# A change to a kernel

A Trainium2 kernel in raw Bass. Each change is traced through the code before it is run; then its result is given, and at the end why.

## The inputs

From the reference program:

~~~python
kernel_name = 'mk_adj_resnorm_d2_adj_r2_6cdda7'
~~~

The reference program's inputs, by name, type and shape:

~~~text
x: float32 [16, 512, 128]
adj: float32 [16, 512, 512]
L0_gnn_W: float32 [128, 128]
L0_gnn_b: float32 [128]
L1_gnn_w_se: float32 [3, 128]
L1_gnn_b_se: float32 [3]
L1_gnn_conv1_w: float32 [128, 128, 1]
L1_gnn_bn1_g: float32 [128]
L1_gnn_bn1_b: float32 [128]
L1_gnn_bn1_m: float32 [128]
L1_gnn_bn1_v: float32 [128]
L1_gnn_conv2_w: float32 [128, 128, 17]
L1_gnn_bn2_g: float32 [128]
L1_gnn_bn2_b: float32 [128]
L1_gnn_bn2_m: float32 [128]
L1_gnn_bn2_v: float32 [128]
L1_gnn_w_msg: float32 [128, 128]
L1_gnn_b_msg: float32 [128]
L1_gnn_w_ih: float32 [384, 256]
L1_gnn_b_ih: float32 [384]
L1_gnn_w_hh: float32 [384, 128]
L1_gnn_b_hh: float32 [384]
~~~

## The kernel

This version passes the check below. Parts that the changes do not touch are left out, as marked.

~~~python
from contextlib import ExitStack
import concourse.bass as bass
from concourse import mybir
FP32 = mybir.dt.float32
FP32R = mybir.dt.float32r
ACT = mybir.ActivationFunctionType
ALU = mybir.AluOpType
G, N, D, TAPS, SE = 16, 512, 128, 17, 3
P = 128
NB = N // P
PAIRS = G // 2
HALO = TAPS // 2
TAP_GROUPS = -(-TAPS // 3)
PRODUCTS = (TAP_GROUPS,) * 3 + (TAPS // 3,)
PADDED = N + 2 * HALO + 2
WIN = N + 2 * HALO
EPS = 1e-5
COLUMNS = {"wmsgT": D, "wseT": SE, "coef": 8, "bih": 3, "bhh": 3, "bn": 8}
DIST_ROWS = 8 * SE
def distance_factors():
    import numpy as np
    hi, lo, minus = (1, 0, 0), (-1, 1, 0), (0, 0, -1)
    twice = lambda f: tuple(2 * x for x in f)
    kinds = [(0, hi, twice(hi)), (0, lo, twice(hi)), (0, hi, twice(lo)), (0, lo, twice(lo)),
             (1, hi, minus), (1, lo, minus), (1, minus, hi), (1, minus, lo)]
    f = np.zeros((P, 8), np.float32)
    for i, (square, moving, stationary) in enumerate(kinds):
        f[SE * i:SE * (i + 1)] = (square, 1 - square) + moving + stationary
    return f
def after(pair, slot):
    return pair * 2 + (slot + 1)
def loaded(pair):
    return (pair + 1) * 16
def of_pair(pair, step, steps):
    return pair * steps + (step + 1)
def gnn_kernel(nc, t, out):
    ctx = ExitStack()
    with ctx:
        def sb(name, shape, dt=FP32):
            return ctx.enter_context(nc.sbuf_tensor(name, shape, dt))
        def sem(name):
            return ctx.enter_context(nc.semaphore(name))
# ... lines 43 to 63 left out
        def two(name, shape, dt=FP32):
            return [sb(f"{name}{s}", shape, dt) for s in range(2)]
        adjT = two("adjT", [P, NB, N])
        adjN = sb("adjN", [P, NB, N])
        xT = two("xT", [P, N])
        xN = two("xN", [P, NB, D])
        deg = two("deg", [P, NB])
        dinv = two("dinv", [P, NB])
        yd = outN = two("yd", [P, NB, D])
# ... lines 73 to 79 left out
        x1l_pair = [sb(f"x1l_{par}", [P, 2, N], FP32R) for par in range(2)]
        x1T = [[v[:, s] for s in range(2)] for v in x1T_pair]
        x1h = [[v[:, s] for s in range(2)] for v in x1h_pair]
        x1l = [[v[:, s] for s in range(2)] for v in x1l_pair]
        hT = two("hT", [P, PADDED])
        diff2, sum1, diff1 = two("diff2", [P, WIN]), two("sum1", [P, WIN]), two("diff1", [P, WIN])
# ... lines 86 to 93 left out
        em = [em_both[:, s] for s in range(2)]
        gc_pair = sb("gc", [P, 2, N])
        gc = xcT = [gc_pair[:, s] for s in range(2)]
        xch, xcl = two("xch", [P, N], FP32R), two("xcl", [P, N], FP32R)
        nmh, nml = dR, dL
        gate_tiles = sb("gate_tiles", [P, 3, 2, N])
        tr = tr1 = q1 = q2 = nT = e3 = [gate_tiles[:, 0, s] for s in range(2)]
        tz = [gate_tiles[:, 1, s] for s in range(2)]
        e1 = e2 = y1 = [gate_tiles[:, 2, s] for s in range(2)]
        early = em_both[:].rearrange("p s b n -> p (s b n)")
        w2 = early[:, 0:3 * TAP_GROUPS * D].rearrange("p (k o) -> p k o", o=D)
        at = 3 * TAP_GROUPS * D
        w2_plus = early[:, at:at + TAP_GROUPS * D].rearrange("p (k o) -> p k o", o=D)
        early = gate_tiles[:].rearrange("p a s n -> p (a s n)")
        staged = early[:, 0:10 * D]
        wih = early[:, 0:6 * D].rearrange("p (k o) -> p k o", k=2)
        whh, w1 = early[:, 6 * D:9 * D], early[:, 9 * D:10 * D]
        w2_minus = early[:, 10 * D:16 * D].rearrange("p (k o) -> p k o", o=D)
        ps = ctx.enter_context(nc.psum_tensor("ps", [P, 8, N], FP32))
        X1_BANK, MSG_BANK, Y1_BANK, ADJ_BANK, Y_BANK = (4, 5), (4, 5), (6, 3), (4, 5), (4, 5)
        CONV1_BANK, EMBED_BANK, GATHER_BANK = 6, 7, (6, 7)
        GATE_R, GATE_Z, GATE_HN, GATE_IN = range(4)
        def bank(i):
            return ps[:, i, :]
        first_in, columns_in, staged_in, taps_in = sem("first_in"), sem("columns_in"), sem("staged_in"), sem("taps_in")
        b0_in, bmsg_in, bse_in = sem("b0_in"), sem("bmsg_in"), sem("bse_in")
        wse_ok, taps_step, w_hi, w_lo = sem("wse_ok"), sem("taps_step"), sem("w_hi"), sem("w_lo")
        fold_ok, fold_step = sem("fold_ok"), sem("fold_step")
        half_ok, fold_var, fold_pow = sem("half_ok"), sem("fold_var"), sem("fold_pow")
        halo_ok, bse_zero, tap_zero = sem("halo_ok"), sem("bse_zero"), sem("tap_zero")
        adjN_in = sem("adjN_in")
        adjT_in = [sem(f"adjT_in{s}") for s in range(2)]
        xT_in = [sem(f"xT_in{s}") for s in range(2)]
        xN_in = [sem(f"xN_in{s}") for s in range(2)]
        out_stored = [sem(f"out_stored{s}") for s in range(2)]
        deg_ok, deg1_ok, dinv_ok, y_mm, yd_ok, l0_mm, z1_ok, z2_ok, z3_ok, y0_ok = (sem(x) for x in (
            "deg_ok deg1_ok dinv_ok y_mm yd_ok l0_mm z1_ok z2_ok z3_ok y0_ok").split())
        mv_ok, var_ok, rstd_ok, shift_ok, x1N_ok = (sem(x) for x in "mv_ok var_ok rstd_ok shift_ok x1N_ok".split())
        x1_mm, x1T_ok, x1h_ok, x1l_ok, c1_mm, h_ok, s_mm, sqr_ok, slin_ok, msg_mm, mb_ok, msg_ok = (sem(x) for x in (
            "x1_mm x1T_ok x1h_ok x1l_ok c1_mm h_ok s_mm sqr_ok slin_ok msg_mm mb_ok msg_ok").split())
        diff2_ok, diff2h_ok, diff2l_ok, sum1_ok, sum1h_ok, sum1l_ok, diff1_ok, diff1h_ok, diff1l_ok = (sem(x) for x in (
            "diff2_ok diff2h_ok diff2l_ok sum1_ok sum1h_ok sum1l_ok diff1_ok diff1h_ok diff1l_ok").split())
        su_ok, suh_ok, suR_ok, suL_ok, dR_ok, dL_ok, dist_mm, exp_ok, em_ok, nm_mm, nmh_ok, nml_ok = (sem(x) for x in (
            "su_ok suh_ok suR_ok suL_ok dR_ok dL_ok dist_mm exp_ok em_ok nm_mm nmh_ok nml_ok").split())
        c2_mm, gc_step, xch_ok, xc_ok, xcl_ok = (sem(x) for x in "c2_mm gc_step xch_ok xc_ok xcl_ok".split())
        r_mm, z_mm, hn_mm, in_mm, tr_ok, tz_ok, tr1_ok, q1_ok, q2_ok, n_ok, e1_ok, e2_ok, e3_ok, y1_ok, y1_mm = (
            sem(x) for x in "r_mm z_mm hn_mm in_mm tr_ok tz_ok tr1_ok q1_ok q2_ok n_ok e1_ok e2_ok e3_ok y1_ok y1_mm".split())
        mv1_ok, var1_ok, rstd1_ok, shift1_ok, out_ok = (sem(x) for x in "mv1_ok var1_ok rstd1_ok shift1_ok out_ok".split())
        w2_halves = [[v[:, sum(PRODUCTS[:i]):sum(PRODUCTS[:i + 1]), :] for v in (w2h, w2l)] for i in range(4)]
        weight_halves = [
            ((w1h[:], w1l[:]), w1, 1.0), ((wseh[:], wsel[:]), wse_rep[:], 1.0),
            (w2_halves[0], w2[:, 0::3, :], 1.0), (w2_halves[1], w2_plus, 0.5), (w2_halves[2], w2_minus, 0.5),
            (w2_halves[3], w2[:, 2:TAPS:3, :], -1.0),
            ((wihh[:], wihl[:]), wih, 1.0), ((whhh[:], whhl[:]), whh, 1.0)]
        X1_WEIGHTS, GATE_WEIGHTS = 2, len(weight_halves)
        block = ctx.enter_context(nc.Block())
        def pair_loop(eng, body):
            body(0, 0, first=True)
            with eng.Fori(1, PAIRS - 2, 2) as pair:
                body(pair, 1)
                body(pair + 1, 0)
            body(PAIRS - 1, 1, last=True)
        @block.sync
        def _(sync):
            def load_features(pair, s, reuse):
                g = bass.ds(pair * 2 + s, 1)
                if reuse:
                    sync.wait_ge(y_mm, after(pair - 1, s))
                sync.dma_start(xT[s][:], t["xT"][g].rearrange("a p n -> p (a n)")).then_inc(xT_in[s], 16)
            def load_nodes(pair, s, reuse):
                g = bass.ds(pair * 2 + s, 1)
                if reuse:
                    sync.wait_ge(y0_ok, after(pair - 1, s))
                sync.dma_start(xN[s][:], t["xN"][g].rearrange("a (b p) n -> p (a b) n", p=P)).then_inc(xN_in[s], 16)
            def load_degrees(pair, s, reuse):
                if reuse:
                    sync.wait_ge(deg_ok, pair * 2 + s)
                sync.dma_start(adjN[:], t["adjN"][bass.ds(pair * 2 + s, 1)].rearrange("a (b p) n -> p (a b) n", p=P)).then_inc(adjN_in, 16)
            def load_edges(pair, s, reuse):
                if reuse:
                    sync.wait_ge(em_ok, after(pair - 1, s))
                sync.dma_start(adjT[s][:], t["adjT"][bass.ds(pair * 2 + s, 1)].rearrange("a (b p) n -> p (a b) n", p=P)).then_inc(adjT_in[s], 16)
            def store(pair, s):
                sync.wait_ge(out_ok, after(pair, s))
                sync.dma_start(out[bass.ds(pair * 2 + s, 1)].rearrange("a (b p) d -> p (a b) d", p=P), outN[s][:]).then_inc(out_stored[s], 16)
            def body(pair, par, first=False, last=False):
                if not last:
                    load_degrees(pair + 1, 0, True)
                    for s in range(2):
                        load_features(pair + 1, s, True)
                        load_nodes(pair + 1, s, True)
                    load_degrees(pair + 1, 1, True)
                if not first:
                    store(pair - 1, 0)
                    store(pair - 1, 1)
                if not last:
                    load_edges(pair + 1, 0, True)
                    load_edges(pair + 1, 1, True)
            sync.dma_start(first_weights[:], t["first_weights"]).then_inc(first_in, 16)
            load_degrees(0, 0, False)
            load_features(0, 0, False)
            load_edges(0, 0, False)
            load_features(0, 1, False)
            load_degrees(0, 1, True)
            sync.dma_start(columns[:], t["columns"]).then_inc(columns_in, 16)
            sync.dma_start(b0_rep[:], t["b0"].partition_broadcast(P)).then_inc(b0_in, 16)
            load_nodes(0, 0, False)
            load_edges(0, 1, False)
            sync.dma_start(staged, t["staged"]).then_inc(staged_in, 16)
            sync.wait_ge(bse_zero, 1)
            sync.dma_start(bse_col[0:DIST_ROWS, :], t["bse"]).then_inc(bse_in, 16)
            load_nodes(0, 1, False)
            sync.dma_start(w2[:, 0:TAPS, :], t["w2T"]).then_inc(taps_in, 16)
            sync.dma_start(bmsg_rep[:], t["bmsg"].partition_broadcast(P)).then_inc(bmsg_in, 16)
            pair_loop(sync, body)
            for s in range(2):
                store(PAIRS - 1, s)
            for s in range(2):
                sync.wait_ge(out_stored[s], 16 * PAIRS)
        @block.tensor
        def _(pe):
            def split3(o, wh, wl, parts, start, stop):
                nc.tensor.matmul(o, wh, parts[0], start=start, stop=False)
                nc.tensor.matmul(o, wh, parts[1], start=False, stop=False)
                return nc.tensor.matmul(o, wl, parts[0], start=False, stop=stop)
            def first_layer_in(pair, s):
                pe.wait_ge(xT_in[s], loaded(pair))
                for b in range(NB):
                    mm = nc.tensor.matmul(bank(Y_BANK[s])[:, b * D:(b + 1) * D], xT[s][:, b * P:(b + 1) * P], w0T,
                                          start=True, stop=True)
                mm.then_inc(y_mm, 1)
            def first_layer_adj(pair, s):
                pe.wait_ge(adjT_in[s], loaded(pair))
                pe.wait_ge(yd_ok, after(pair, s))
                for nb in range(NB):
                    for mb in range(NB):
                        mm = nc.tensor.matmul(bank(ADJ_BANK[s])[:, nb * D:(nb + 1) * D], adjT[s][:, mb, nb * P:(nb + 1) * P],
                                              yd[s][:, mb, :], start=mb == 0, stop=mb == NB - 1)
                mm.then_inc(l0_mm, 1)
            def transpose_x1(pair, s):
                pe.wait_ge(x1N_ok, after(pair, s))
                for b in range(NB):
                    mm = nc.tensor.transpose(bank(X1_BANK[s])[:, b * P:(b + 1) * P], x1N[s][:, b, :], ident)
                mm.then_inc(x1_mm, 1)
            def x1_products(pair, par, s, first):
                xs = (x1h[par][s], x1l[par][s])
                pe.wait_ge(x1h_ok, after(pair, s))
                pe.wait_ge(x1l_ok, after(pair, s))
                if s == 0 and not first:
                    pe.wait_ge(nml_ok, after(pair - 1, 1))
# ... lines 244 to 251 left out
            def messages(pair, par, s):
                pe.wait_ge(x1T_ok, after(pair, s))
                for b in range(NB):
                    mm = nc.tensor.matmul(bank(MSG_BANK[s])[:, b * D:(b + 1) * D], x1T[par][s][:, b * P:(b + 1) * P], wmsgT,
                                          start=True, stop=True)
                mm.then_inc(msg_mm, 1)
# ... lines 258 to 292 left out
            def gather(pair, s):
                pe.wait_ge(em_ok, after(pair, s))
                pe.wait_ge(msg_ok, after(pair, s))
                for b in range(NB):
                    mm = nc.tensor.matmul(bank(GATHER_BANK[s]), msg[s][:, b, :], em[s][:, b, :], start=b == 0, stop=b == NB - 1)
                mm.then_inc(nm_mm, 1)
            def cols(g):
                return slice(g * D, (g + 1) * D)
            def gate(pair, par, s, g):
                if g == GATE_R:
                    pe.wait_ge(xch_ok, after(pair, s))
                    pe.wait_ge(xcl_ok, after(pair, s))
                    pe.wait_ge(nmh_ok, after(pair, s))
                    pe.wait_ge(nml_ok, after(pair, s))
                if s == 1:
                    pe.wait_ge((tr_ok, tz_ok)[g], after(pair, 0))
                split3(bank(g), whhh[:, cols(g)], whhl[:, cols(g)], (x1h[par][s], x1l[par][s]), True, False)
                split3(bank(g), wihh[:, 0, cols(g)], wihl[:, 0, cols(g)], (xch[s][:], xcl[s][:]), False, False)
                split3(bank(g), wihh[:, 1, cols(g)], wihl[:, 1, cols(g)], (nmh[s][:], nml[s][:]), False, True).then_inc((r_mm, z_mm)[g], 1)
            def gates_n(pair, par, s):
                if s == 1:
                    pe.wait_ge(q1_ok, after(pair, 0))
                split3(bank(GATE_HN), whhh[:, cols(2)], whhl[:, cols(2)], (x1h[par][s], x1l[par][s]), True, True).then_inc(hn_mm, 1)
                if s == 1:
                    pe.wait_ge(q2_ok, after(pair, 0))
                split3(bank(GATE_IN), wihh[:, 0, cols(2)], wihl[:, 0, cols(2)], (xch[s][:], xcl[s][:]), True, False)
                split3(bank(GATE_IN), wihh[:, 1, cols(2)], wihl[:, 1, cols(2)], (nmh[s][:], nml[s][:]), False, True).then_inc(in_mm, 1)
            def transpose_y1(pair, s):
                pe.wait_ge(y1_ok, after(pair, s))
                for b in range(NB):
                    mm = nc.tensor.transpose(bank(Y1_BANK[s])[:, b * P:(b + 1) * P], y1[s][:, b * P:(b + 1) * P], ident)
                mm.then_inc(y1_mm, 1)
# ... lines 325 to 359 left out
                gate(pair, par, 1, GATE_Z)
                gates_n(pair, par, 1)
                if not last:
                    pe.wait_ge(h_ok, after(pair + 1, 1))
                else:
                    pe.wait_ge(nml_ok, after(pair, 1))
                transpose_y1(pair, 0)
            pe.wait_ge(first_in, 16)
            for s in range(2):
                first_layer_in(0, s)
                first_layer_adj(0, s)
            transpose_x1(0, 0)
            pe.wait_ge(w_hi, X1_WEIGHTS)
            pe.wait_ge(w_lo, X1_WEIGHTS)
            pe.wait_ge(columns_in, 16)
            x1_products(0, 0, 0, True)
            transpose_x1(0, 1)
            messages(0, 0, 0)
            x1_products(0, 0, 1, True)
            messages(0, 0, 1)
            pair_loop(pe, body)
            transpose_y1(PAIRS - 1, 1)
        @block.scalar
        def _(act):
            def scaled_blocks(out_, src, rs, sh):
                for b in range(NB):
                    i = nc.scalar.activation(out_[:, b, :], src[:, b, :], ACT.Identity, bias=sh[:, b:b + 1], scale=rs[:, b:b + 1])
                return i
            def degree(pair, s):
                act.wait_ge(adjN_in, (pair * 2 + (s + 1)) * 16)
                for b in range(NB):
                    i = nc.scalar.activation(adjN[:, b, :], adjN[:, b, :], ACT.Copy, accum_out=deg[s][:, b:b + 1])
                i.then_inc(deg_ok, 1)
            def weights_hi(start, stop):
                for dst, src, factor in weight_halves[start:stop]:
                    nc.scalar.activation(dst[0], src, ACT.Copy, scale=factor).then_inc(w_hi, 1)
            def x1_norm(pair, s):
                act.wait_ge(shift_ok, after(pair, s))
                scaled_blocks(x1N[s], y0[s], rstd[s], shift[s]).then_inc(x1N_ok, 1)
            def x1_out(pair, par, s, reuse):
                act.wait_ge(x1_mm, after(pair, s))
                if reuse:
                    act.wait_ge(y1_ok, after(pair - 2, s))
                nc.scalar.activation(x1T[par][s], bank(X1_BANK[s]), ACT.Copy).then_inc(x1T_ok, 1)
                nc.scalar.activation(x1h[par][s], bank(X1_BANK[s]), ACT.Copy).then_inc(x1h_ok, 1)
            def conv1_out(pair, s, first):
                act.wait_ge(c1_mm, after(pair, s))
                if not first:
                    act.wait_ge(sum1_ok, after(pair - 1, s))
                    act.wait_ge(diff1_ok, after(pair - 1, s))
                    act.wait_ge(diff2_ok, after(pair - 1, s))
                nc.scalar.activation(hT[s][:, HALO:HALO + N], bank(CONV1_BANK), ACT.Relu, bias=bn_fac[:, 1:2],
                                     scale=bn_fac[:, 0:1]).then_inc(h_ok, 1)
            def window_hi(pair, s, src, dst, src_ok, dst_ok, first):
                act.wait_ge(src_ok, after(pair, s))
                if not first:
                    act.wait_ge(c2_mm, of_pair(pair - 1, 3, 4))
                nc.scalar.activation(dst[:, s].rearrange("p e i -> p i e"), src.rearrange("p (i e) -> p i e", e=2),
                                     ACT.Copy).then_inc(dst_ok, 1)
            def embed_out(pair, s, first):
                act.wait_ge(s_mm, after(pair, s))
                if not first:
                    act.wait_ge(dL_ok, after(pair - 1, s))
                nc.scalar.activation(sqr[s][:], bank(EMBED_BANK), ACT.Square, bias=bse_col[:, 0:1]).then_inc(sqr_ok, 1)
                nc.scalar.activation(slin[s][:], bank(EMBED_BANK), ACT.Identity, bias=bse_lin[:, 0:1], scale=coef[:, 1:2]).then_inc(slin_ok, 1)
            def message_out(pair, s):
                act.wait_ge(mb_ok, after(pair, s))
                nc.scalar.activation(msg[s][:], mb_[s][:], ACT.Relu).then_inc(msg_ok, 1)
            def out_norm(pair, s, last):
                act.wait_ge(shift1_ok, after(pair, s))
                if last:
                    act.wait_ge(out_stored[s], loaded(pair - 1))
                else:
                    act.wait_ge(z1_ok, after(pair + 1, s))
                scaled_blocks(outN[s], bank(Y1_BANK[s]).rearrange("p (b d) -> p b d", b=NB), rstd1[s], shift1[s]).then_inc(out_ok, 1)
            def exps(pair, s, first):
                act.wait_ge(dist_mm, after(pair, s))
                if not first:
                    act.wait_ge(nm_mm, after(pair - 1, s))
                nc.scalar.activation(em[s].rearrange("p a b -> p (a b)"), ps[:, 4:8, :].rearrange("p a b -> p (a b)"),
                                     ACT.Exp).then_inc(exp_ok, 1)
            def conv2_out(pair, s, first):
                act.wait_ge(gc_step, of_pair(pair, 5, 6))
                if not first:
                    act.wait_ge(in_mm, after(pair - 1, s))
                nc.scalar.activation(xch[s][:], gc[s], ACT.Relu, bias=bn_fac[:, 3:4]).then_inc(xch_ok, 1)
                nc.scalar.activation(xcT[s], gc[s], ACT.Relu, bias=bn_fac[:, 3:4]).then_inc(xc_ok, 1)
            def gather_out(pair, s):
                act.wait_ge(nm_mm, after(pair, s))
                nc.scalar.activation(nmh[s][:], bank(GATHER_BANK[s]), ACT.Copy).then_inc(nmh_ok, 1)
            def gate_r_out(pair, s, first):
                act.wait_ge(r_mm, after(pair, s))
                if not first:
                    act.wait_ge(y1_ok, after(pair - 1, s))
                nc.scalar.activation(tr[s], bank(GATE_R), ACT.Tanh, bias=gbias[:, 0:1], scale=0.5).then_inc(tr_ok, 1)
            def gate_z_out(pair, s):
                act.wait_ge(z_mm, after(pair, s))
                nc.scalar.activation(tz[s], bank(GATE_Z), ACT.Tanh, bias=gbias[:, 1:2], scale=0.5).then_inc(tz_ok, 1)
            def new_state(pair, s):
                act.wait_ge(q2_ok, after(pair, s))
                nc.scalar.activation(nT[s], q2[s], ACT.Tanh, bias=bih[:, 2:3]).then_inc(n_ok, 1)
            def body(pair, par, first=False, last=False):
                if not last:
                    degree(pair + 1, 0)
                if not first:
                    out_norm(pair - 1, 0, False)
# ... lines 466 to 470 left out
                if not last:
                    degree(pair + 1, 1)
                conv2_out(pair, 0, first)
                conv2_out(pair, 1, first)
                gather_out(pair, 0)
                if not last:
                    x1_norm(pair + 1, 0)
                gather_out(pair, 1)
                gate_r_out(pair, 0, first)
                gate_z_out(pair, 0)
                if not last:
                    x1_out(pair + 1, 1 - par, 0, not first)
                    x1_norm(pair + 1, 1)
                new_state(pair, 0)
                if not last:
                    conv1_out(pair + 1, 0, False)
                    x1_out(pair + 1, 1 - par, 1, not first)
                    embed_out(pair + 1, 0, False)
                    window_hi(pair + 1, 0, diff2[0][:], diff2h, diff2_ok, diff2h_ok, False)
                gate_r_out(pair, 1, first)
                if not last:
                    conv1_out(pair + 1, 1, False)
                    embed_out(pair + 1, 1, False)
                    window_hi(pair + 1, 1, diff2[1][:], diff2h, diff2_ok, diff2h_ok, False)
                    message_out(pair + 1, 0)
                gate_z_out(pair, 1)
                if not last:
                    window_hi(pair + 1, 0, sum1[0][:], sum1h, sum1_ok, sum1h_ok, False)
                    window_hi(pair + 1, 0, diff1[0][:], diff1h, diff1_ok, diff1h_ok, False)
                    window_hi(pair + 1, 1, sum1[1][:], sum1h, sum1_ok, sum1h_ok, False)
                    window_hi(pair + 1, 1, diff1[1][:], diff1h, diff1_ok, diff1h_ok, False)
                new_state(pair, 1)
            degree(0, 0)
            degree(0, 1)
            act.wait_ge(staged_in, 16)
            act.wait_ge(wse_ok, 1)
            weights_hi(0, X1_WEIGHTS)
            x1_norm(0, 0)
            x1_out(0, 0, 0, False)
            x1_norm(0, 1)
            act.wait_ge(fold_ok, 1)
            act.wait_ge(halo_ok, 2)
            act.wait_ge(bse_in, 16)
            conv1_out(0, 0, True)
            embed_out(0, 0, True)
            x1_out(0, 0, 1, False)
            act.wait_ge(taps_in, 16)
            act.wait_ge(tap_zero, 1)
            weights_hi(X1_WEIGHTS, X1_WEIGHTS + 1)
            window_hi(0, 0, diff2[0][:], diff2h, diff2_ok, diff2h_ok, True)
            conv1_out(0, 1, True)
            embed_out(0, 1, True)
            window_hi(0, 1, diff2[1][:], diff2h, diff2_ok, diff2h_ok, True)
            message_out(0, 0)
            act.wait_ge(taps_step, 3)
            weights_hi(X1_WEIGHTS + 1, X1_WEIGHTS + 3)
            for s in range(2):
                window_hi(0, s, sum1[s][:], sum1h, sum1_ok, sum1h_ok, True)
                window_hi(0, s, diff1[s][:], diff1h, diff1_ok, diff1h_ok, True)
            weights_hi(X1_WEIGHTS + 3, GATE_WEIGHTS)
            pair_loop(act, body)
            for s in range(2):
                out_norm(PAIRS - 1, s, True)
        @block.vector
        def _(dve):
            def blocks(x):
                return x.rearrange("p (b d) -> p b d", b=NB)
            def norm(pair, s, src, m, st, rs, sh, mv_ok, var_ok, rstd_ok, shift_ok):
                for b in range(NB):
                    nc.vector.bn_stats(st[s][:, b, :], src[:, b, :])
                dve.drain()
                for b in range(NB):
                    i = nc.vector.bn_aggr(m[s][:, b, :], st[s][:, b, :])
                i.then_inc(mv_ok, 1)
                dve.wait_ge(mv_ok, after(pair, s))
                nc.vector.tensor_scalar(rs[s][:], m[s][:, :, 1], EPS, None, ALU.add).then_inc(var_ok, 1)
            def norm_shift(pair, s, m, rs, sh, rstd_ok, shift_ok):
                dve.wait_ge(rstd_ok, after(pair, s))
                nc.vector.scalar_tensor_tensor(sh[s][:], m[s][:, :, 0], -1.0, rs[s][:], ALU.mult, ALU.mult).then_inc(shift_ok, 1)
            def degree(pair, s):
                dve.wait_ge(deg_ok, after(pair, s))
                nc.vector.tensor_scalar(deg[s][:], deg[s][:], 1.0, None, ALU.add).then_inc(deg1_ok, 1)
            def scale_in(pair, s, reuse):
                dve.wait_ge(dinv_ok, after(pair, s))
                dve.wait_ge(y_mm, after(pair, s))
                if reuse:
                    dve.wait_ge(out_stored[s], loaded(pair - 2))
                nc.vector.tensor_tensor(yd[s][:], blocks(bank(Y_BANK[s])), dinv[s][:].unsqueeze(2).to_broadcast([P, NB, D]),
                                        ALU.mult).then_inc(yd_ok, 1)
            def first_layer_out(pair, s):
                dve.wait_ge(l0_mm, after(pair, s))
                nc.vector.tensor_tensor(z1[s][:], blocks(bank(ADJ_BANK[s])), yd[s][:], ALU.add).then_inc(z1_ok, 1)
            def first_layer_sum(pair, s):
                dve.wait_ge(z3_ok, after(pair, s))
                dve.wait_ge(xN_in[s], loaded(pair))
                nc.vector.scalar_tensor_tensor(y0[s][:].rearrange("p b d -> p (b d)"), z3[s][:].rearrange("p b d -> p (b d)"), 0.0,
                                               xN[s][:].rearrange("p b d -> p (b d)"), ALU.max, ALU.add).then_inc(y0_ok, 1)
            def first_layer_norm(pair, s):
                dve.wait_ge(y0_ok, after(pair, s))
                norm(pair, s, y0[s], mv, stats, rstd, shift, mv_ok, var_ok, rstd_ok, shift_ok)
            def x1_lo(pair, par, s):
                dve.wait_ge(x1h_ok, after(pair, s))
                dve.wait_ge(x1T_ok, after(pair, s))
                nc.vector.tensor_tensor(x1l[par][s], x1T[par][s], x1h[par][s].bitcast(FP32), ALU.subtract).then_inc(x1l_ok, 1)
            def window_diff2(pair, s):
                dve.wait_ge(h_ok, after(pair, s))
                nc.vector.tensor_tensor(diff2[s][:], hT[s][:, 0:WIN], hT[s][:, 2:WIN + 2], ALU.subtract).then_inc(diff2_ok, 1)
            def window_lo(pair, s, src, hi, lo, hi_ok, lo_ok):
                dve.wait_ge(hi_ok, after(pair, s))
                nc.vector.tensor_tensor(lo[:, s].rearrange("p e i -> p i e"), src.rearrange("p (i e) -> p i e", e=2),
                                        hi[:, s].bitcast(FP32).rearrange("p e i -> p i e"), ALU.subtract).then_inc(lo_ok, 1)
            def dist_rows(pair, s):
                dve.wait_ge(sqr_ok, after(pair, s))
                dve.wait_ge(slin_ok, after(pair, s))
                nc.vector.scalar_tensor_tensor(su[s][:], sqr[s][:], coef[:, 0:1], slin[s][:], ALU.mult, ALU.add).then_inc(su_ok, 1)
                dve.wait_ge(su_ok, after(pair, s))
                nc.vector.tensor_copy(suh[:], su[s][:]).then_inc(suh_ok, 1)
                nc.vector.tensor_scalar(suR[s][:], su[s][:], coef[:, 3:4], coef[:, 4:5], ALU.mult, ALU.add).then_inc(suR_ok, 1)
                nc.vector.tensor_scalar(suL[s][:], su[s][:], coef[:, 6:7], coef[:, 7:8], ALU.mult, ALU.add).then_inc(suL_ok, 1)
            def dist_operands(pair, s):
                dve.wait_ge(suh_ok, after(pair, s))
                dve.wait_ge(suR_ok, after(pair, s))
                nc.vector.scalar_tensor_tensor(dR[s][:], suh[:].bitcast(FP32), coef[:, 2:3], suR[s][:], ALU.mult, ALU.add).then_inc(dR_ok, 1)
                dve.wait_ge(suL_ok, after(pair, s))
                nc.vector.scalar_tensor_tensor(dL[s][:], suh[:].bitcast(FP32), coef[:, 5:6], suL[s][:], ALU.mult, ALU.add).then_inc(dL_ok, 1)
            def message_out(pair, s, first):
                dve.wait_ge(msg_mm, after(pair, s))
                if not first:
                    dve.wait_ge(nm_mm, after(pair - 1, s))
                nc.vector.tensor_tensor(mb_[s][:], blocks(bank(MSG_BANK[s])), bmsg_rep[:].unsqueeze(1).to_broadcast([P, NB, D]),
                                        ALU.add).then_inc(mb_ok, 1)
            def mask(pair, s):
                dve.wait_ge(exp_ok, after(pair, s))
                nc.vector.tensor_tensor(em[s], em[s], adjT[s][:], ALU.mult).then_inc(em_ok, 1)
            def half(v, odd):
                return v.rearrange("p s (t e) -> p s t e", e=2)[:, :, :, odd]
            def combine(pair, par, step, first):
                product, odd, factor, before = ((1, 0, bn_fac[:, 2:3], None), (1, 1, bn_fac[:, 2:3], None), (2, 0, bn_fac[:, 2:3], 0),
                                                (2, 1, bn_minus[:], 1), (0, 0, bn_fac[:, 2:3], 2), (3, 1, bn_fac[:, 2:3], 3))[step]
                dve.wait_ge(c2_mm, of_pair(pair, product, 4))
                if before is not None:
                    dve.wait_ge(gc_step, of_pair(pair, before, 6))
                elif step == 0 and not first:
                    dve.wait_ge(xcl_ok, after(pair - 1, 1))
                added = x1T_pair[par][:] if before is None else gc_pair[:]
                nc.vector.scalar_tensor_tensor(half(gc_pair[:], odd), bank(product).rearrange("p (s t) -> p s t", s=2), factor,
                                               half(added, odd), ALU.mult, ALU.add).then_inc(gc_step, 1)
            def xc_lo(pair, s):
                dve.wait_ge(xc_ok, after(pair, s))
                dve.wait_ge(xch_ok, after(pair, s))
                nc.vector.tensor_tensor(xcl[s][:], xcT[s], xch[s][:].bitcast(FP32), ALU.subtract).then_inc(xcl_ok, 1)
            def nm_lo(pair, s):
                dve.wait_ge(nmh_ok, after(pair, s))
                nc.vector.tensor_tensor(nml[s][:], bank(GATHER_BANK[s]), nmh[s][:].bitcast(FP32), ALU.subtract).then_inc(nml_ok, 1)
            def gate_r_out(pair, s):
                dve.wait_ge(tr_ok, after(pair, s))
                nc.vector.tensor_scalar(tr1[s], tr[s], 1.0, 0.5, ALU.add, ALU.mult).then_inc(tr1_ok, 1)
            def new_state_in(pair, s):
                dve.wait_ge(tr1_ok, after(pair, s))
                dve.wait_ge(hn_mm, after(pair, s))
                nc.vector.scalar_tensor_tensor(q1[s], bank(GATE_HN), bhh[:, 2:3], tr1[s], ALU.add, ALU.mult).then_inc(q1_ok, 1)
                dve.wait_ge(q1_ok, after(pair, s))
                dve.wait_ge(in_mm, after(pair, s))
                nc.vector.tensor_tensor(q2[s], bank(GATE_IN), q1[s], ALU.add).then_inc(q2_ok, 1)
            def state_out(pair, s):
                dve.wait_ge(e1_ok, after(pair, s))
                nc.vector.scalar_tensor_tensor(e2[s], tz[s], 1.0, e1[s], ALU.add, ALU.mult).then_inc(e2_ok, 1)
                dve.wait_ge(e2_ok, after(pair, s))
                dve.wait_ge(e3_ok, after(pair, s))
                nc.vector.scalar_tensor_tensor(y1[s], e2[s], 0.5, e3[s], ALU.mult, ALU.add).then_inc(y1_ok, 1)
            def second_norm(pair, s):
                dve.wait_ge(y1_mm, after(pair, s))
                norm(pair, s, blocks(bank(Y1_BANK[s])), mv1, stats1, rstd1, shift1, mv1_ok, var1_ok, rstd1_ok, shift1_ok)
            def second_shift(pair, s):
                norm_shift(pair, s, mv1, rstd1, shift1, rstd1_ok, shift1_ok)
            def first_shift(pair, s):
                norm_shift(pair, s, mv, rstd, shift, rstd_ok, shift_ok)
            def body(pair, par, first=False, last=False):
                if not first:
                    second_norm(pair - 1, 0)
                dist_operands(pair, 0)
                if not first:
                    second_shift(pair - 1, 0)
                    state_out(pair - 1, 1)
                message_out(pair, 1, first)
                dist_rows(pair, 1)
                if not first:
                    second_norm(pair - 1, 1)
                dist_operands(pair, 1)
                if not first:
                    second_shift(pair - 1, 1)
                combine(pair, par, 0, first)
                combine(pair, par, 1, first)
                if not last:
                    degree(pair + 1, 0)
                mask(pair, 0)
                combine(pair, par, 2, first)
                combine(pair, par, 3, first)
                combine(pair, par, 4, first)
                mask(pair, 1)
                combine(pair, par, 5, first)
                if not last:
                    scale_in(pair + 1, 0, not first)
                    degree(pair + 1, 1)
                xc_lo(pair, 0)
                xc_lo(pair, 1)
                if not last:
                    scale_in(pair + 1, 1, not first)
                nm_lo(pair, 0)
                if not last:
                    first_layer_out(pair + 1, 0)
                    first_layer_sum(pair + 1, 0)
                    first_layer_out(pair + 1, 1)
                    first_layer_norm(pair + 1, 0)
                    first_shift(pair + 1, 0)
                nm_lo(pair, 1)
                if not last:
                    first_layer_sum(pair + 1, 1)
                    first_layer_norm(pair + 1, 1)
                gate_r_out(pair, 0)
                if not last:
                    x1_lo(pair + 1, 1 - par, 0)
                    first_shift(pair + 1, 1)
                new_state_in(pair, 0)
                if not last:
                    x1_lo(pair + 1, 1 - par, 1)
                    window_diff2(pair + 1, 0)
                state_out(pair, 0)
                if not last:
                    message_out(pair + 1, 0, False)
                    window_lo(pair + 1, 0, diff2[0][:], diff2h, diff2l, diff2h_ok, diff2l_ok)
                    window_diff2(pair + 1, 1)
                    dist_rows(pair + 1, 0)
                    window_lo(pair + 1, 1, diff2[1][:], diff2h, diff2l, diff2h_ok, diff2l_ok)
                gate_r_out(pair, 1)
                if not last:
                    window_lo(pair + 1, 0, sum1[0][:], sum1h, sum1l, sum1h_ok, sum1l_ok)
                new_state_in(pair, 1)
                if not last:
                    window_lo(pair + 1, 1, sum1[1][:], sum1h, sum1l, sum1h_ok, sum1l_ok)
            bn4 = bn.rearrange("p (l k) -> p k l", l=2)
            fac = bn_fac[:].rearrange("p (l k) -> p k l", l=2)
            def small_weights():
                dve.wait_ge(columns_in, 16)
                nc.vector.tensor_copy(wse_rep[:, 0:DIST_ROWS].rearrange("p (a b) -> p a b", b=SE),
                                      wseT.unsqueeze(1).to_broadcast([P, DIST_ROWS // SE, SE])).then_inc(wse_ok, 1)
                nc.vector.tensor_scalar(bn_tmp[:, 0:2], bn4[:, 3, :], EPS, None, ALU.add).then_inc(fold_var, 1)
                nc.vector.tensor_tensor(gbias2[:, 0:2], bih[:, 0:2], bhh[:, 0:2], ALU.add).then_inc(fold_step, 1)
            def small_weights_folded():
                dve.wait_ge(fold_step, 1)
                nc.vector.tensor_scalar(gbias[:, 0:2], gbias2[:, 0:2], 0.5, None, ALU.mult).then_inc(fold_step, 1)
                dve.wait_ge(fold_pow, 1)
                nc.vector.tensor_tensor(fac[:, 0, :], bn4[:, 0, :], bn_tmp[:, 0:2], ALU.mult).then_inc(fold_step, 1)
                dve.wait_ge(fold_step, 3)
                nc.vector.tensor_tensor(bn_tmp[:, 2:4], bn4[:, 2, :], fac[:, 0, :], ALU.mult).then_inc(fold_step, 1)
                nc.vector.tensor_scalar(bn_minus[:], bn_fac[:, 2:3], -1.0, None, ALU.mult).then_inc(fold_step, 1)
                dve.wait_ge(fold_step, 5)
                nc.vector.tensor_tensor(fac[:, 1, :], bn4[:, 1, :], bn_tmp[:, 2:4], ALU.subtract).then_inc(fold_step, 1)
                dve.wait_ge(bse_in, 16)
                nc.vector.tensor_tensor(bse_lin[:], bse_col[:], coef[:, 1:2], ALU.mult).then_inc(fold_ok, 1)
            def tap_sums():
                dve.wait_ge(taps_in, 16)
                dve.wait_ge(tap_zero, 1)
                nc.vector.tensor_tensor(w2_plus, w2[:, 0::3, :], w2[:, 2::3, :], ALU.add).then_inc(taps_step, 1)
                dve.wait_ge(taps_step, 1)
                nc.vector.tensor_tensor(w2_minus, w2_plus, w2[:, 1::3, :], ALU.subtract).then_inc(taps_step, 1)
                dve.wait_ge(taps_step, 2)
                nc.vector.tensor_tensor(w2_plus, w2_plus, w2[:, 1::3, :], ALU.add).then_inc(taps_step, 1)
            def weights_lo(start, stop):
                for i, ((hi, lo), whole, factor) in enumerate(weight_halves[start:stop]):
                    dve.wait_ge(w_hi, start + i + 1)
                    nc.vector.scalar_tensor_tensor(lo, whole, factor, hi.bitcast(FP32), ALU.mult, ALU.subtract).then_inc(w_lo, 1)
            nc.vector.memset(wse_rep[:], 0.0)
            degree(0, 0)
            scale_in(0, 0, False)
            degree(0, 1)
            first_layer_out(0, 0)
            scale_in(0, 1, False)
            small_weights()
            first_layer_sum(0, 0)
            first_layer_norm(0, 0)
            first_layer_out(0, 1)
            small_weights_folded()
            first_shift(0, 0)
            weights_lo(0, X1_WEIGHTS)
            first_layer_sum(0, 1)
            first_layer_norm(0, 1)
            x1_lo(0, 0, 0)
            first_shift(0, 1)
            tap_sums()
            window_diff2(0, 0)
            x1_lo(0, 0, 1)
            weights_lo(X1_WEIGHTS, X1_WEIGHTS + 1)
            dve.wait_ge(bmsg_in, 16)
            message_out(0, 0, True)
            window_lo(0, 0, diff2[0][:], diff2h, diff2l, diff2h_ok, diff2l_ok)
            window_diff2(0, 1)
            dist_rows(0, 0)
            window_lo(0, 1, diff2[1][:], diff2h, diff2l, diff2h_ok, diff2l_ok)
            for s in range(2):
                window_lo(0, s, sum1[s][:], sum1h, sum1l, sum1h_ok, sum1l_ok)
            weights_lo(X1_WEIGHTS + 1, GATE_WEIGHTS)
            pair_loop(dve, body)
            second_norm(PAIRS - 1, 0)
            state_out(PAIRS - 1, 1)
            second_shift(PAIRS - 1, 0)
            second_norm(PAIRS - 1, 1)
            second_shift(PAIRS - 1, 1)
        @block.gpsimd
        def _(pool):
            def rsqrt(tile, ready, done):
                pool.wait_ge(*ready)
                nc.gpsimd.tensor_tensor(tile, tile, neg_half[:, 0:tile.shape[1]], ALU.pow).then_inc(done, 1)
            def degrees(pair, s):
                pool.wait_ge(deg1_ok, after(pair, s))
                nc.gpsimd.tensor_tensor(dinv[s][:], deg[s][:], neg_half[:], ALU.pow).then_inc(dinv_ok, 1)
            def first_layer_scale(pair, s):
                pool.wait_ge(z1_ok, after(pair, s))
                nc.gpsimd.tensor_tensor(z2[s][:], z1[s][:], dinv[s][:].unsqueeze(2).to_broadcast([P, NB, D]), ALU.mult).then_inc(z2_ok, 1)
            def first_layer_bias(pair, s):
                pool.wait_ge(z2_ok, after(pair, s))
                nc.gpsimd.tensor_tensor(z3[s][:], z2[s][:], b0_rep[:].unsqueeze(1).to_broadcast([P, NB, D]), ALU.add).then_inc(z3_ok, 1)
            def first_rsqrt(pair, s):
                rsqrt(rstd[s][:], (var_ok, after(pair, s)), rstd_ok)
            def second_rsqrt(pair, s):
                rsqrt(rstd1[s][:], (var1_ok, after(pair, s)), rstd1_ok)
            def windows(pair, s, kind, first):
                pool.wait_ge(h_ok, after(pair, s))
                if kind == "sum1":
                    if not first:
                        pool.wait_ge(sum1l_ok, after(pair - 1, s))
                    nc.gpsimd.tensor_tensor(sum1[s][:], hT[s][:, 0:WIN], hT[s][:, 1:WIN + 1], ALU.add).then_inc(sum1_ok, 1)
                else:
                    nc.gpsimd.tensor_tensor(diff1[s][:], hT[s][:, 1:WIN + 1], hT[s][:, 0:WIN], ALU.subtract).then_inc(diff1_ok, 1)
            def diff1_lo(pair, s):
                pool.wait_ge(diff1h_ok, after(pair, s))
                nc.gpsimd.tensor_tensor(diff1l[:, s].rearrange("p e i -> p i e"), diff1[s][:].rearrange("p (i e) -> p i e", e=2),
                                        diff1h[:, s].bitcast(FP32).rearrange("p e i -> p i e"), ALU.subtract).then_inc(diff1l_ok, 1)
            def state_minus(pair, s, par):
                pool.wait_ge(n_ok, after(pair, s))
                nc.gpsimd.tensor_tensor(e1[s], x1T[par][s], nT[s], ALU.subtract).then_inc(e1_ok, 1)
            def state_plus(pair, s, par):
                pool.wait_ge(e1_ok, after(pair, s))
                nc.gpsimd.tensor_tensor(e3[s], x1T[par][s], nT[s], ALU.add).then_inc(e3_ok, 1)
            def body(pair, par, first=False, last=False):
                diff1_lo(pair, 0)
# ... lines 817 to 865 left out
def kernel(**inputs):
# ... lines 867 to 870 left out
    L = {k[len("L1_gnn_"):]: v for k, v in a.items() if k.startswith("L1_gnn_")}
    arrays = {
        "adjN": a["adj"], "adjT": a["adj"].transpose(0, 2, 1), "xN": a["x"], "xT": a["x"].transpose(0, 2, 1),
        "first_weights": np.concatenate([a["L0_gnn_W"].T, np.eye(P, dtype=np.float32)], axis=1),
        "columns": np.concatenate([
# ... lines 876 to 879 left out
        "bse": np.tile(L["b_se"], DIST_ROWS // SE)[:, None],
# ... lines 881 to 883 left out
    t = {k[3:]: nc.dram_tensor(k, v.shape, mybir.dt.from_np(v.dtype), kind="ExternalInput").ap() for k, v in arrays.items()}
    out = nc.dram_tensor("out", (G, N, D), FP32, kind="ExternalOutput").ap()
# ... lines 886 to 889 left out
~~~

## The check

Each version is built for the chip and then run in the instruction-level simulator with its race detector on. The run must end, and the outputs must be finite and agree with the reference within bounds. A version can fail by a data race, a semaphore race, a deadlock, NaN or inf, wrong values, a read of memory that it has not written, or a refusal by the build. The simulator fills memory that was never written with NaN and refuses most reads of bytes that still belong to an earlier tile.

## Change 1, to the kernel above

~~~diff
--- before.py
+++ after.py
@@ -119,6 +119,7 @@
         b0_in, bmsg_in, bse_in = sem("b0_in"), sem("bmsg_in"), sem("bse_in")
         wse_ok, taps_step, w_hi, w_lo = sem("wse_ok"), sem("taps_step"), sem("w_hi"), sem("w_lo")
         fold_ok, fold_step = sem("fold_ok"), sem("fold_step")
+        half_deg_ok = sem("half_deg_ok")
         half_ok, fold_var, fold_pow = sem("half_ok"), sem("fold_var"), sem("fold_pow")
         halo_ok, bse_zero, tap_zero = sem("halo_ok"), sem("bse_zero"), sem("tap_zero")
         adjN_in = sem("adjN_in")
@@ -167,7 +168,7 @@
                 sync.dma_start(xN[s][:], t["xN"][g].rearrange("a (b p) n -> p (a b) n", p=P)).then_inc(xN_in[s], 16)
             def load_degrees(pair, s, reuse):
                 if reuse:
-                    sync.wait_ge(deg_ok, pair * 2 + s)
+                    sync.wait_ge(deg1_ok, pair * 2 + s)
                 sync.dma_start(adjN[:], t["adjN"][bass.ds(pair * 2 + s, 1)].rearrange("a (b p) n -> p (a b) n", p=P)).then_inc(adjN_in, 16)
             def load_edges(pair, s, reuse):
                 if reuse:
@@ -385,9 +386,9 @@
                 for b in range(NB):
                     i = nc.scalar.activation(out_[:, b, :], src[:, b, :], ACT.Identity, bias=sh[:, b:b + 1], scale=rs[:, b:b + 1])
                 return i
-            def degree(pair, s):
+            def degree(pair, s, count=NB):
                 act.wait_ge(adjN_in, (pair * 2 + (s + 1)) * 16)
-                for b in range(NB):
+                for b in range(count):
                     i = nc.scalar.activation(adjN[:, b, :], adjN[:, b, :], ACT.Copy, accum_out=deg[s][:, b:b + 1])
                 i.then_inc(deg_ok, 1)
             def weights_hi(start, stop):
@@ -400,8 +401,8 @@
                 act.wait_ge(x1_mm, after(pair, s))
                 if reuse:
                     act.wait_ge(y1_ok, after(pair - 2, s))
+                nc.scalar.activation(x1h[par][s], bank(X1_BANK[s]), ACT.Copy).then_inc(x1h_ok, 1)
                 nc.scalar.activation(x1T[par][s], bank(X1_BANK[s]), ACT.Copy).then_inc(x1T_ok, 1)
-                nc.scalar.activation(x1h[par][s], bank(X1_BANK[s]), ACT.Copy).then_inc(x1h_ok, 1)
             def conv1_out(pair, s, first):
                 act.wait_ge(c1_mm, after(pair, s))
                 if not first:
@@ -500,8 +501,8 @@
                     window_hi(pair + 1, 1, sum1[1][:], sum1h, sum1_ok, sum1h_ok, False)
                     window_hi(pair + 1, 1, diff1[1][:], diff1h, diff1_ok, diff1h_ok, False)
                 new_state(pair, 1)
-            degree(0, 0)
-            degree(0, 1)
+            for s in range(2):
+                degree(0, s, NB // 2)
             act.wait_ge(staged_in, 16)
             act.wait_ge(wse_ok, 1)
             weights_hi(0, X1_WEIGHTS)
@@ -570,8 +571,7 @@
                 norm(pair, s, y0[s], mv, stats, rstd, shift, mv_ok, var_ok, rstd_ok, shift_ok)
             def x1_lo(pair, par, s):
                 dve.wait_ge(x1h_ok, after(pair, s))
-                dve.wait_ge(x1T_ok, after(pair, s))
-                nc.vector.tensor_tensor(x1l[par][s], x1T[par][s], x1h[par][s].bitcast(FP32), ALU.subtract).then_inc(x1l_ok, 1)
+                nc.vector.tensor_tensor(x1l[par][s], bank(X1_BANK[s]), x1h[par][s].bitcast(FP32), ALU.subtract).then_inc(x1l_ok, 1)
             def window_diff2(pair, s):
                 dve.wait_ge(h_ok, after(pair, s))
                 nc.vector.tensor_tensor(diff2[s][:], hT[s][:, 0:WIN], hT[s][:, 2:WIN + 2], ALU.subtract).then_inc(diff2_ok, 1)
@@ -653,12 +653,12 @@
                     second_shift(pair - 1, 0)
                     state_out(pair - 1, 1)
                 message_out(pair, 1, first)
+                if not first:
+                    second_norm(pair - 1, 1)
                 dist_rows(pair, 1)
                 if not first:
-                    second_norm(pair - 1, 1)
+                    second_shift(pair - 1, 1)
                 dist_operands(pair, 1)
-                if not first:
-                    second_shift(pair - 1, 1)
                 combine(pair, par, 0, first)
                 combine(pair, par, 1, first)
                 if not last:
@@ -687,9 +687,10 @@
                 if not last:
                     first_layer_sum(pair + 1, 1)
                     first_layer_norm(pair + 1, 1)
+                if not last:
+                    x1_lo(pair + 1, 1 - par, 0)
                 gate_r_out(pair, 0)
                 if not last:
-                    x1_lo(pair + 1, 1 - par, 0)
                     first_shift(pair + 1, 1)
                 new_state_in(pair, 0)
                 if not last:
@@ -740,10 +741,15 @@
                 for i, ((hi, lo), whole, factor) in enumerate(weight_halves[start:stop]):
                     dve.wait_ge(w_hi, start + i + 1)
                     nc.vector.scalar_tensor_tensor(lo, whole, factor, hi.bitcast(FP32), ALU.mult, ALU.subtract).then_inc(w_lo, 1)
+            def first_degree(s):
+                dve.wait_ge(adjN_in, (s + 1) * 16)
+                nc.vector.tensor_reduce(deg[s][:, NB // 2:NB], adjN[:, NB // 2:NB, :], mybir.AxisListType.X, ALU.add).then_inc(half_deg_ok, 1)
+                dve.wait_ge(half_deg_ok, s + 1)
+                degree(0, s)
             nc.vector.memset(wse_rep[:], 0.0)
-            degree(0, 0)
+            first_degree(0)
             scale_in(0, 0, False)
-            degree(0, 1)
+            first_degree(1)
             first_layer_out(0, 0)
             scale_in(0, 1, False)
             small_weights()
~~~

### Trace

1. Hunks in order.
- Adds semaphore `half_deg_ok`.
- `load_degrees`: the reuse wait on `adjN` moves from `deg_ok` to `deg1_ok`, same count `pair * 2 + s`.
- ScalarE `degree` takes `count`; it touches `adjN[:, b, :]` and `deg[s][:, b:b + 1]` for `b < count`.
- ScalarE `x1_out`: the `x1h` copy now comes before the `x1T` copy; both read `bank(X1_BANK[s])`, banks 4 and 5.
- ScalarE prologue: `degree(0, s, NB // 2)`, blocks 0 and 1 only.
- VectorE `x1_lo`: drops the wait on `x1T_ok` and reads `bank(X1_BANK[s])` instead of `x1T[par][s]`.
- VectorE `body`: `second_norm(pair - 1, 1)` moves ahead of `dist_rows(pair, 1)`, and `second_shift(pair - 1, 1)` ahead of `dist_operands(pair, 1)`.
- VectorE `body`: `x1_lo(pair + 1, 1 - par, 0)` moves ahead of `gate_r_out(pair, 0)`.
- VectorE `first_degree(s)`: `tensor_reduce` of `adjN[:, 2:4, :]` into `deg[s][:, 2:4]`, `half_deg_ok`, then `degree(0, s)`.

2. Degree split, graph 0. The first `load_degrees(0, 0, False)` takes `adjN_in` to 16. ScalarE waits for (0 + 1) * 16 = 16, rewrites `adjN` blocks 0 and 1 in place, writes `deg[0][:, 0:2]`, and raises `deg_ok` to 1. VectorE waits for `adjN_in` 16, reads blocks 2 and 3, and writes `deg[0][:, 2:4]`. Do the two engines touch the same bytes? Blocks 0..1 against 2..3 and columns 0..1 against 2..3 are disjoint. The reduce maps [128, 2, 512] along X to [128, 2], fp32, SBUF to SBUF, which is a free-dimension reduction on VectorE.

3. Is all of `deg[s]` written before `tensor_scalar(deg[s][:], deg[s][:], 1.0, ...)` reads it? `dve.wait_ge(half_deg_ok, s + 1)` covers the VectorE half and `dve.wait_ge(deg_ok, after(pair, s))` covers the ScalarE half: 1 and 1 for s = 0, 2 and 2 for s = 1. All four columns are in place.

4. Reload of `adjN`. `load_degrees(0, 1, True)` waits for `deg1_ok` >= 1. That increment sits on the VectorE `tensor_scalar`, which ran after `half_deg_ok` >= 1 and `deg_ok` >= 1, so both readers of graph 0 have finished. `adjN_in` then reaches 32, the value both engines wait for at s = 1. `load_degrees(1, 0, True)` waits for 2, given by `first_degree(1)`. `load_degrees(1, 1, True)` waits for 3, given by VectorE `degree(1, 0)` in `body(0)`. The last, `load_degrees(7, 1, True)`, waits for 15, given by `degree(7, 0)` in `body(6)`. Only one load is in flight on `adjN_in` at a time.

5. Can the later wait stall the sync queue for ever? VectorE `degree(1, 0)` follows `combine` steps 0 and 1 of pair 0, which need `c2_mm`. The transfers queued behind `load_degrees(1, 1, True)` are the stores of the previous pair and the edges of the next pair. No printed wait ahead of `degree(pair + 1, 0)` in the VectorE body names `out_stored` or `adjT_in`. In the prologue, `first_degree(0)` needs only the first load, so `columns`, `staged` and the rest follow once `deg1_ok` is 1.

6. The TensorE `body`, `conv2`, `distance`, part of `x1_products` and part of `kernel` are left out; nothing below rests on them.

7. `x1_out(0, 0, 0, False)` against `x1_lo(0, 0, 0)`. ScalarE waits for `x1_mm` >= 1, then issues two reads of bank 4:
`nc.scalar.activation(x1h[par][s], bank(X1_BANK[s]), ACT.Copy).then_inc(x1h_ok, 1)`
`nc.scalar.activation(x1T[par][s], bank(X1_BANK[s]), ACT.Copy).then_inc(x1T_ok, 1)`
VectorE `x1_lo` holds a single wait, `dve.wait_ge(x1h_ok, after(pair, s))`, value 1, and then reads `bank(X1_BANK[s])`, also bank 4, all 128 partitions. The operand is legal: one PSUM input, one SBUF input. The bytes were written by `transpose_x1(0, 0)`, ordered through `x1_mm` and `x1h_ok`.

8. Does anything keep the VectorE read of bank 4 apart from the second ScalarE read? `x1h_ok` reaches 1 when the first copy completes, which is when the `x1T` copy becomes free to run. The wait on `x1T_ok` was the line removed. Earlier VectorE waits in the prologue are on `z3_ok`, `y0_ok`, `mv_ok`, `rstd_ok`, `w_hi` 1 and 2, `xN_in` and the fold semaphores. `w_hi` comes from `weights_hi(0, X1_WEIGHTS)`, which ScalarE issues before `x1_out`. None derives from `x1T_ok`. On the ScalarE side the `x1T` copy waits for nothing from `x1_lo`. The Trainium skill, page "PSUM — Partial Sum Buffer", states that two engines on one bank and quadrant at the same time raise a collision error, a ScalarE read against a VectorE read included, and that colliding readers mostly get wrong data. The two reads of bank 4 are unordered, so this is a PSUM bank conflict.

9. The same pair recurs. For s = 1 in the prologue, `x1_lo(0, 0, 1)` waits for `x1h_ok` >= 2 and reads bank 5 beside the `x1T` copy of `x1_out(0, 0, 1, False)`. In `body(3)`, `x1_lo(4, 0, 0)` waits for 9 and reads bank 4 directly after `first_layer_norm(4, 1)`. The last is `x1_lo(7, 1, 1)` in `body(6)`, waiting for 16.

10. Next writer of the bank. `messages` writes `bank(MSG_BANK[s])`, also banks 4 and 5, after `pe.wait_ge(x1T_ok, after(pair, s))`. Could it overwrite what `x1_lo` still reads? In the prologue `x1_products(0, 0, 0, True)` precedes `messages(0, 0, 0)` and holds `pe.wait_ge(x1l_ok, after(pair, s))`, and s = 1 has the same order. That wait closes it for pair 0; the loop order is left out.

11. Moved `x1_lo(pair + 1, 1 - par, 0)`. It needs ScalarE `x1_out(pair + 1, ..., 0)`, which follows `gate_r_out(pair, 0, first)` and `gate_z_out(pair, 0)`. Those wait for `r_mm`, `z_mm` and `y1_ok` of the previous pair, not for `tr1_ok`. For s = 0 `gate` needs `xcl_ok` and `nml_ok`, raised earlier in the VectorE body. The printed lines show no cycle.

12. Moved `second_norm(pair - 1, 1)` and `second_shift(pair - 1, 1)`. The first waits for `y1_mm` at `after(pair - 1, 1)`; where TensorE issues that transpose in the loop is left out. `suh` is a single tile, read by `dist_operands(pair, 0)` and rewritten by `dist_rows(pair, 1)`. Between them still lies `dve.wait_ge(su_ok, after(pair, s))` on a later VectorE instruction, and for pairs after the first the drain inside `norm` now lies there too. The reads in `dist_operands(pair, 1)` keep their waits on `suh_ok`, `suR_ok` and `suL_ok`.

13. Weighing. The degree split and the `adjN` reload close on printed waits, and the new operands are legal. The first fault in program order is step 8: the VectorE read of bank 4 in `x1_lo(0, 0, 0)` has no ordering against the ScalarE `x1T` copy on any schedule, and it arises in the prologue, ahead of anything the reordered loop body could cause. A stall from the reorders is not shown by the printed lines and would come later. The forecast is failure by a PSUM bank conflict, reported as a data race.

Verdict before the run: it fails with a data race (chance of passing: 12 in 100).

### Result

The version failed with a data race.

~~~text
PsumBankConflict: PSUM bank conflict (core 0): DVE READ(ps) and the earlier Activation READ(ps) both use PSUM bank 4, partitions 0-31, and nothing orders them: the earlier instruction is Activation instruction #12 and engine DVE is only synchronized with Activation instructions through #11.
Prior Instruction I-1393 : ACT Activation out=[dt.float32@x1T_0_set:[[1024, 128], [1, 512]]] in=[dt.float32@ps_set+2048:[[4096, 128], [1, 512]], 0, 1, 0] func=ActivationFunctionType.Copy  update:S[x1T_ok]++1
Current Instruction I-1948 : DVE TensorTensor wait:S[x1h_ok]>=1 out=[dt.float32r@x1l_0_set:[[1024, 128], [1, 512]]] in=[dt.float32@ps_set+2048:[[4096, 128], [1, 512]], dt.float32@x1h_0_set:[[1024, 128], [1, 512]]] op=AluOpType.subtract  update:S[x1l_ok]++1
~~~

## Trying a fix

Step 8 found this. Activation #12 is I-1393, the `x1T` copy; DVE I-1948 waits only for `x1h_ok` >= 1, synchronizing through #11, the `x1h` copy. Restoring the `x1T_ok` wait orders every `x1_lo`, both slots, and keeps the new copy order and PSUM read.

~~~diff
--- before.py
+++ after.py
@@ -572,4 +572,5 @@
             def x1_lo(pair, par, s):
                 dve.wait_ge(x1h_ok, after(pair, s))
+                dve.wait_ge(x1T_ok, after(pair, s))
                 nc.vector.tensor_tensor(x1l[par][s], bank(X1_BANK[s]), x1h[par][s].bitcast(FP32), ALU.subtract).then_inc(x1l_ok, 1)
             def window_diff2(pair, s):
~~~

`x1T_ok` at `after(pair, s)` comes after both ScalarE copies of that bank, so the VectorE read follows them. The open risk is `messages`, which writes the bank after `x1T_ok`; the prologue's `x1_products` waits for `x1l_ok` first, and the loop likely keeps that order, since the original `x1h` read needed it too. The moved norms and `x1_lo` show no cycle in the printed lines. Passing is likely. Chance of passing: 85 in 100.

The patched version passed the check.

The run confirms that waiting for `x1T_ok` orders both ScalarE reads of the bank ahead of `x1_lo`; it was not run on a chip. The patch cures the fault and keeps the PSUM read and the new copy order, but gives up the dropped wait, so `x1_lo` cannot start beside the `x1T` copy. That `messages` follows `x1_products` in the loop was a guess at left-out lines; the simulator raised no conflict there.

## Why change 1 failed

The rule is the Trainium skill's, page "PSUM — Partial Sum Buffer": two engines may not use one bank and quadrant at once, read against read included. On a chip the harm comes whenever the two reads overlap. Before the change `x1_lo` read `x1T[par][s]` in SBUF and never touched the bank. `nm_lo` also reads a bank after a ScalarE copy, but `gather_out` holds one read of it, and `nmh_ok` rides on that read.

The trace in hindsight. Step 8 decided it. Step 6 is false where it says that nothing below rests on the left-out lines: steps 10, 11 and 12 touch on the order of the TensorE `body`. Step 5 slips once: `load_degrees(1, 1, True)` lies in `body(0, 0, first=True)`, which issues no stores, so only the edge loads of pair 1 follow it in that body. The list of earlier VectorE waits in step 8 is incomplete (it omits `adjN_in`, `half_deg_ok`, `deg_ok`, `dinv_ok`, `y_mm`, `l0_mm`, `columns_in` and `bse_in`), but none of these derives from `x1T_ok`, so its conclusion stands. The patched version keeps the degree split, the `deg1_ok` wait and the reordered VectorE body, which settles for the simulator the stall doubts of steps 5, 11 and 12. It also keeps the PSUM read in `x1_lo`, so the doubt of step 10 about `messages` in the loop is settled there too.

To carry over. When a change moves an operand from an SBUF copy to the PSUM bank it was copied from, list every instruction of another engine that touches that bank in the same quadrants, reads included, and check that each is ordered either before or after the new read.
